# A change to a kernel

A Trainium2 kernel in raw Bass. Each change is traced through the code before it is run; then its result is given, and at the end why.

## The inputs

From the reference program:

~~~python
kernel_name = 'mk_vit_tower_cls_d1_tok_img768_r4_37ea9d'
~~~

The reference program's inputs, by name, type and shape:

~~~text
x: float32 [8, 3, 128, 128]
cls_tok: float32 [1, 1, 192]
L0_tok_patch_w: float32 [192, 3, 16, 16]
L0_tok_patch_b: float32 [192]
L0_tok_ln_g: float32 [192]
L0_tok_ln_b: float32 [192]
L0_tok_qkv_w: float32 [192, 576]
L0_tok_qkv_b: float32 [576]
L0_tok_proj_w: float32 [192, 192]
L0_tok_proj_b: float32 [192]
L0_tok_ff1_w: float32 [192, 768]
L0_tok_ff1_b: float32 [768]
L0_tok_ff2_w: float32 [768, 192]
L0_tok_ff2_b: float32 [192]
L0_attn_qkv_w: float32 [576, 192]
L0_attn_proj_w: float32 [192, 192]
L0_attn_proj_b: float32 [192]
L0_attn_rand_matrix: float32 [12, 16, 32]
L0_ffn_norm1_w: float32 [192]
L0_ffn_norm1_b: float32 [192]
L0_ffn_qkv_w: float32 [576, 192]
L0_ffn_qkv_b: float32 [576]
L0_ffn_proj_w: float32 [192, 192]
L0_ffn_proj_b: float32 [192]
L0_ffn_norm2_w: float32 [192]
L0_ffn_norm2_b: float32 [192]
L0_ffn_w_gate: float32 [192, 8]
L0_ffn_W1: float32 [8, 192, 768]
L0_ffn_b1: float32 [8, 768]
L0_ffn_W2: float32 [8, 768, 192]
L0_ffn_b2: float32 [8, 192]
~~~

## The kernel

This version passes the check below. Parts that the changes do not touch are left out, as marked.

~~~python
from contextlib import ExitStack
import numpy as np
import concourse.bass as bass
from concourse import mybir
F32 = mybir.dt.float32
F32R = mybir.dt.float32r
ALU = mybir.AluOpType
ACT = mybir.ActivationFunctionType
AXX = mybir.AxisListType.X
IMAGES = 8
PATCHES = 64
TOKENS = PATCHES + 1
D = 192
CH = 96
KC = D // CH
HEADS = 12
HD = D // HEADS
PAD = 32
HPC = 128 // PAD
HC = HEADS // HPC
HQ = HEADS // KC
HIDDEN = 768
FC = HIDDEN // 128
EXPERTS = 8
GROUPS = 2
GI = IMAGES // GROUPS
ALL = IMAGES * TOKENS
NG = GI * TOKENS
GATE_ROWS = 104
GATE_TILES = ALL // GATE_ROWS
EPS = 1e-5
DENOM_EPS = 1e-12
FEATURES = 2 * HD
SCALE = float(HD) ** -0.5
# ... lines 35 to 38 left out
def build_tower(nc, dram, out):
    ctx = ExitStack()
    with ctx:
        def sem(name):
            return ctx.enter_context(nc.semaphore(name))
        cursor = [-(-nc.sbuf_base // 64) * 64]
        def reserve(nbytes):
            at = cursor[0]
            cursor[0] += -(-nbytes // 64) * 64
            return at
        def place(name, shape, at, dt=F32):
            return nc.alloc_sbuf_tensor_at(name, shape, dt, offset=at)
        def own(name, shape, dt=F32):
            return place(name, shape, reserve(4 * int(np.prod(shape[1:]))), dt)
# ... lines 53 to 65 left out
        def vec(name, c=None):
            i = 2 * COLS96.index(name)
            return cols96[:, i:i + KC] if c is None else cols96[:, i + c:i + c + 1]
        def place128(name):
            return sum(w for _, w in COLS128[:[n for n, _ in COLS128].index(name)])
        def col(name, j):
            i = place128(name) + j
            return cols128[:, i:i + 1]
        h = own("h", [CH, KC, ALL])
        x2 = own("x2", [CH, KC, ALL])
        xp = own("xp", [CH, KC, ALL])
# ... lines 77 to 86 left out
        id0 = x2
        ffo = nrm
        x1 = xp
        at_s1 = reserve(4 * (2 * KC * HIDDEN + 2 * FC * D))
        tok_off = [at_s1]
        def tok_place(name, shape):
            t = place(name, shape, tok_off[0])
            tok_off[0] += 4 * int(np.prod(shape[1:]))
            return t
# ... lines 96 to 101 left out
        for blk in ("perf", "ffn"):
# ... lines 103 to 152 left out
        xh = own("xh", [CH, KC, ALL], F32R)
        xl = own("xl", [CH, KC, ALL], F32R)
# ... lines 155 to 160 left out
        ps = ctx.enter_context(nc.psum_tensor("ps", [128, 8, 512], F32))
        gates_dram = nc.dram_tensor("gates_by_expert", [EXPERTS, ALL], F32, kind="Internal").ap()
        PS = FC // 2
# ... lines 164 to 200 left out
        x1_hi = sem("x1_hi")
        x1_lo = sem("x1_lo")
# ... lines 203 to 217 left out
        v_ready = sem("v_ready")
        v_taken = sem("v_taken")
# ... lines 220 to 225 left out
        proj_taken = sem("proj_taken")
# ... lines 227 to 271 left out
        out_ready = sem("out_ready")
        stored = sem("stored")
        block = ctx.enter_context(nc.Block())
        def cols(g, tokens):
            return slice(g * GI * tokens, (g + 1) * GI * tokens)
        def mean_bank(n, g):
            return 4 * (n % 2) + 2 * g
        def var_bank(n, g):
            return 4 * (n % 2) + 2 * g + 1
        def proj_bank(p, g, m):
            return 4 * (p % 2) + 2 * g + m
        PATCH0, FF1_0, Q0, K0, PT0, VB, OB = 4, 4, 4, 6, 4, 6, 7
        KLB, PVB, KVB, POB = (0, 7), 1, 2, 3
        @block.sync
        def _(sp):
            def load_patches(i, g):
                k, c = slice(2 * i, 2 * i + 2), cols(g, PATCHES)
                sp.dma_start(patches[:, k, c], dram["patches"][:, k, c]).then_inc(loaded[f"patches{i}_{g}"], 16)
# ... lines 290 to 305 left out
            def first_weights(u, row):
                sp.wait_ge(w1_lo, u)
                sp.dma_start(w1f[:], row(dram["w1"])).then_inc(w1_loaded, 16)
            def second_weights(u, row):
                sp.wait_ge(w2_lo, u)
                sp.dma_start(w2f[:], row(dram["w2"])).then_inc(w2_loaded, 16)
            def next_gates(u, s):
                sp.dma_start(gate_b[s][:], gates_dram[bass.ds(u, 1), :].partition_broadcast(128)
                             ).then_inc(g_loaded[s], 16)
# ... lines 315 to 332 left out
        def _(pool):
# ... lines 334 to 346 left out
            def lo1(s, u):
                pool.wait_ge(w1_hi, u + 1)
                nc.gpsimd.tensor_tensor(w1l[s][:], w1f[:], w1h[s][:].bitcast(F32), ALU.subtract).then_inc(w1_lo, 1)
            def lo2(s, u):
                pool.wait_ge(w2_hi, u + 1)
                nc.gpsimd.tensor_tensor(w2l[s][:], w2f[:], w2h[s][:].bitcast(F32), ALU.subtract).then_inc(w2_lo, 1)
            pool.wait_ge(ffw2_hi, 1)
            nc.gpsimd.tensor_tensor(w2l[0][:], ff2_w[:], w2h[0][:].bitcast(F32), ALU.subtract).then_inc(ffw2_lo, 1)
            pool.wait_ge(ffw1_hi, 1)
            nc.gpsimd.tensor_tensor(w1l[0][:], ff1_w[:], w1h[0][:].bitcast(F32), ALU.subtract).then_inc(ffw1_lo, 1)
            q_half = q_img[0:CH, 0:KC, :]
            pool.wait_ge(q_taken, KC)
            copies(PATCHES, q_half, qS, ffo, s_ready, v_ready, 0, lambda: pool.wait_ge(q_taken, GROUPS * KC))
            lo1(0, 0)
            pool.wait_ge(f_done, 2 * HC)
            copies(TOKENS, q_img[:], fk, nrm, kl_ready, perf_vready, 0, lambda: pool.wait_ge(f_done, 2 * GROUPS * HC))
            for g in range(GROUPS):
                c = cols(g, TOKENS)
# ... lines 365 to 376 left out
            def iteration(u, s, last=False):
                if not last:
                    lo1(1 - s, u + 1)
                lo2(s, u)
# ... lines 381 to 386 left out
        def _(act):
            def squares(n, T, g):
                c = cols(g, T)
                act.wait_ge(ln_xc, GROUPS * n + g + 1)
                if n:
                    act.wait_ge(ln_var, GROUPS * n)
                nc.scalar.activation(sq[:, :, c], xc[:, :, c], ACT.Square).then_inc(ln_sq, 1)
            def twice_scale(n, T, g):
                c = cols(g, T)
                act.wait_ge(ln_var, GROUPS * n + g + 1)
                nc.scalar.activation(rstd2[:, c], ps[0:CH, var_bank(n, g), 0:GI * T], ACT.Ln,
                                     scale=1.0 + EPS, bias=eps_eps_col[:, 0:1]).then_inc(twice_log, 1)
                act.wait_ge(twice_log, g + 1)
                nc.scalar.activation(rstd2[:, c], rstd2[:, c], ACT.Exp, scale=-0.5).then_inc(twice_rstd, 1)
            def scale(n, T, g):
                c, v = cols(g, T), GROUPS * n + g + 1
                act.wait_ge(ln_var, v)
                nc.scalar.activation(rstd[:, c], ps[0:CH, var_bank(n, g), 0:GI * T], ACT.Ln,
                                     bias=eps_col[:, 0:1]).then_inc(ln_log, 1)
                act.wait_ge(ln_log, v)
                nc.scalar.activation(rstd[:, c], rstd[:, c], ACT.Exp, scale=-0.5).then_inc(ln_rstd, 1)
            def gelus(f, g):
                for m in range(FC):
                    t = (f * GROUPS + g) * FC + m
                    act.wait_ge(ff1_ready, t + 1)
                    nc.scalar.activation(hid[:, m, cols(g, PATCHES)], ps[:, FF1_0 + t % 4, 0:GI * PATCHES],
                                         ACT.Gelu_apprx_tanh, bias=col("tok_ff1_b", m)).then_inc(ff1_gelu, 1)
            def take_q(a, T, bias, tiles):
                for i in tiles:
                    g, c = divmod(i, KC)
                    t = a * GROUPS * KC + i
                    act.wait_ge(q_ready, t + 1)
                    nc.scalar.activation(qS[:, c, cols(g, T)], ps[0:CH, Q0 + t % 2, 0:GI * T], ACT.Identity,
                                         bias=vec(bias, c)).then_inc(q_taken, 1)
            def attention(a, T, between=None):
                def exp(b):
                    n = IMAGES * a + b
                    act.wait_ge(sub_done, n + 1)
                    act.wait_ge(pt_ready, n)
                    nc.scalar.activation(eprob[0:T, :, 0:T], prob[0:T, :, 0:T], ACT.Exp,
                                         scale=SCALE).then_inc(exp_done, 1)
                def take_pt(b):
                    n = IMAGES * a + b
                    act.wait_ge(pt_ready, n + 1)
                    half = HEADS // 2
                    for j in range(2):
                        last = nc.scalar.copy(
                            probT[0:T, half * j:half * (j + 1), 0:T],
                            ps[0:T, PT0 + j, 0:half * T].rearrange("p (h t) -> p h t", t=T))
                    last.then_inc(pt_taken, 1)
                def reciprocal(b):
                    n = IMAGES * a + b
                    act.wait_ge(den_ready, n + 1)
                    nc.scalar.activation(lden[:, :, 0:T], den[:, :, 0:T], ACT.Ln).then_inc(den_log, 1)
                    act.wait_ge(den_log, n + 1)
                    nc.scalar.activation(rden[:, :, 0:T], lden[:, :, 0:T], ACT.Exp,
                                         scale=-1.0).then_inc(rden_ready, 1)
                exp(0)
                take_pt(0)
                with act.Fori(1, IMAGES) as b:
                    exp(b)
                    reciprocal(b - 1)
                    take_pt(b)
                if between:
                    between()
                reciprocal(IMAGES - 1)
            def exp_and_log():
                nc.scalar.preload_act_table_set("natural_log_exp_and_others")
# ... lines 455 to 468 left out
            scale(0, PATCHES, 1)
            act.wait_ge(loaded["cols128"], 16)
            for g in range(GROUPS):
                gelus(0, g)
            exp_and_log()
            take_q(0, PATCHES, "tok_q_b", range(GROUPS * KC))
            def round_x1(g):
                act.wait_ge(proj_taken, 2 * (g + 1))
                c = cols(g, PATCHES)
                nc.scalar.copy(xh[:, :, c], x1[:, :, c]).then_inc(x1_hi, 1)
            attention(0, PATCHES, lambda: round_x1(0))
            gelus(1, 0)
            round_x1(1)
            gelus(1, 1)
            exp_and_log()
            act.wait_ge(w1_loaded, 16)
            nc.scalar.copy(w1h[0][:], w1f[:]).then_inc(w1_hi, 1)
            def feature_input(t):
                act.wait_ge(f_ready, t + 1)
                if t >= 2:
                    act.wait_ge(f_done, t - 1)
                nc.scalar.activation(flin[:, t % 2, :], ps[:, t % 4, 0:NG], ACT.Identity,
                                     scale=col("feat_mul", 0), bias=col("feat_add", 0)).then_inc(f_lin, 1)
            squares(1, TOKENS, 0)
            scale(1, TOKENS, 0)
# ... lines 494 to 505 left out
            def take_kv(b):
                act.wait_ge(kv_ready, b + 1)
                for j in range(HPC):
                    r = slice(PAD * j, PAD * (j + 1))
                    last = nc.scalar.activation(
                        kvbd[r, :, r], ps[r, KVB, 0:HC * 128].rearrange("p (c n) -> p c n", c=HC)[:, :, r],
                        ACT.Copy, scale=1.0 / FEATURES)
                last.then_inc(kv_taken, 1)
            def key_features(b, half):
                act.wait_ge(kl_ready, b + 1)
                nc.scalar.activation(kfeat[:, half], ps[0:TOKENS, KLB[half], 0:HC * 128],
                                     ACT.Exp).then_inc(kf_done, 1)
            def take_values(b):
                act.wait_ge(perf_vready, b + 1)
                if not (isinstance(b, int) and b == 0):
                    act.wait_ge(kv_ready, b)
                nc.scalar.copy(vpad[:, :, 0:HD],
                               ps[0:TOKENS, PVB, 0:D].rearrange("p (h d) -> p h d", d=HD)
                               ).then_inc(perf_vtaken, 1)
            def take_out(n, half):
                act.wait_ge(perf_oready, n)
                if not (isinstance(n, int) and n < 3):
                    act.wait_ge(perf_odone, n - 2)
                nc.scalar.copy(o_img[:, half], ps[:, POB, 0:HC * TOKENS].rearrange(
                    "p (c t) -> p c t", t=TOKENS)).then_inc(perf_otaken, 1)
            def sums_reciprocal(n, half):
                act.wait_ge(perf_den, n)
                nc.scalar.activation(rsums[:, half], sums[:, half], ACT.Ln).then_inc(perf_log, 1)
                act.wait_ge(perf_log, n)
                nc.scalar.activation(rsums[:, half], rsums[:, half], ACT.Exp, scale=-1.0).then_inc(perf_rden, 1)
            def perf_step(b, half):
                key_features(b + 1, 1 - half)
                if not (isinstance(b, int) and b == 0):
                    take_out(b, 1 - half)
                take_values(b + 1)
                take_kv(b)
                if not (isinstance(b, int) and b == 0):
                    sums_reciprocal(b, 1 - half)
# ... lines 544 to 558 left out
            scale(2, TOKENS, 0)
            squares(2, TOKENS, 1)
            take_q(1, TOKENS, "ffn_q_b", [0])
            twice_scale(2, TOKENS, 1)
            scale(2, TOKENS, 1)
            take_q(1, TOKENS, "ffn_q_b", range(1, GROUPS * KC))
            attention(1, TOKENS)
            for g in range(GROUPS):
                squares(3, TOKENS, g)
                scale(3, TOKENS, g)
            act.wait_ge(gchain, 8)
            nc.scalar.activation(gates[:], logit[:], ACT.Exp).then_inc(gexp, 1)
            def hi1(s, u):
                act.wait_ge(w1_loaded, 16 * (u + 1))
                nc.scalar.copy(w1h[s][:], w1f[:]).then_inc(w1_hi, 1)
            def hi2(s, u):
                act.wait_ge(w2_loaded, 16 * (u + 1))
                nc.scalar.copy(w2h[s][:], w2f[:]).then_inc(w2_hi, 1)
            def rounded(u, m):
                t = FC * u + m
                act.wait_ge(gated, t + 1)
                nc.scalar.copy(hh[:, m, :], gh[m % 2][:]).then_inc(h_hi, 1)
            def gelu(u, m):
                t = FC * u + m
                act.wait_ge(e1_ready, t + 1)
                p = 2 * (m % 2)
                nc.scalar.activation(hg[:, m, :].rearrange("p (g t) -> p g t", g=GROUPS), ps[:, p:p + 2, 0:NG],
                                     ACT.Gelu, bias=cols128[:, bass.ds(place128("b1") + t, 1)]).then_inc(e1_gelu, 1)
            def iteration(u, s, first=False, last=False):
                for m in range(FC):
                    if not first:
                        rounded(u - 1, m)
                    gelu(u, m)
                    if m == 1 and not last:
                        hi1(1 - s, u + 1)
                    if m == 3:
                        hi2(s, u)
# ... lines 596 to 605 left out
        def _(dve):
            def centre_tokens(n, T, src, g):
                dve.wait_ge(ln_mean, GROUPS * n + g + 1)
                mean = ps[0:CH, mean_bank(n, g), 0:GI * T].unsqueeze(1).to_broadcast([CH, KC, GI * T])
                c = cols(g, T)
                nc.vector.tensor_tensor(xc[:, :, c], src[:, :, c], mean, ALU.subtract).then_inc(ln_xc, 1)
            def scale_tokens(n, T, g, dst=z, by=rstd, ready=ln_rstd, turn=None):
                dve.wait_ge(ready, GROUPS * n + g + 1 if turn is None else turn)
                dve.wait_ge(ln_xc, GROUPS * n + g + 1)
                c = cols(g, T)
                nc.vector.tensor_tensor(dst[:, :, c], xc[:, :, c], by[:, c].unsqueeze(1).to_broadcast(
                    [CH, KC, GI * T]), ALU.mult).then_inc(ln_z, 1)
            def affine(n, g, w, b, dst, done):
                dve.wait_ge(ln_z, GROUPS * n + g + 1)
                for c in range(KC):
                    last = nc.vector.tensor_scalar(dst[:, c, cols(g, TOKENS)], z[:, c, cols(g, TOKENS)],
                                                   vec(w, c), vec(b, c), ALU.mult, ALU.add)
                last.then_inc(done, 1)
            def take_k(a, T, bias, tiles):
                for i in tiles:
                    g, c = divmod(i, KC)
                    t = a * GROUPS * KC + i
                    dve.wait_ge(k_ready, t + 1)
                    nc.vector.scalar_tensor_tensor(
                        kbd[:, c, :, cols(g, T)],
                        ps[0:CH, K0 + t % 2, 0:GI * T].unsqueeze(1).to_broadcast([CH, HQ, GI * T]),
                        vec(bias, c),
                        headmask[:].unsqueeze(2).to_broadcast([CH, HQ, GI * T]),
                        ALU.add, ALU.mult).then_inc(k_taken, 1)
            shuffle = [HD + i % HD for i in range(PAD)]
            def attention(a, T, blk, between):
                first = IMAGES * a
                def take_v(n):
                    dve.wait_ge(v_ready, n + 1)
                    nc.vector.tensor_tensor(vpad[0:T, :, 0:HD],
                                            ps[0:T, VB, 0:D].rearrange("p (h d) -> p h d", d=HD),
                                            v_bias[blk][0:T], ALU.add).then_inc(v_taken, 1)
                def centre(n, half):
                    dve.wait_ge(s_ready, n + 1)
                    sc = ps[0:T, 2 * half:2 * half + KC, 0:HQ * T].rearrange("p c (h t) -> p c h t", t=T)
                    nc.vector.tensor_reduce(rowmax[0:T, half].rearrange("p (c h) -> p c h", c=KC), sc,
                                            AXX, ALU.max).then_inc(max_ready, 1)
                    dve.wait_ge(max_ready, n + 1)
                    if not (isinstance(n, int) and n == 0):
                        dve.wait_ge(exp_done, n)
                    m = rowmax[0:T, half].rearrange("p (c h) -> p c h", c=KC).unsqueeze(3).to_broadcast(
                        [T, KC, HQ, T])
                    nc.vector.tensor_tensor(
                        prob[0:T, :, 0:T].rearrange("p (c h) t -> p c h t", c=KC), sc, m,
                        ALU.subtract).then_inc(sub_done, 1)
                def normalise(n1):
                    dve.wait_ge(consts_set, 4)
                    dve.wait_ge(o_ready, n1)
                    o = ps[:, OB, 0:HC * T].rearrange("p (c t) -> p c t", t=T)
                    nc.vector.stream_shuffle(den[:, :, 0:T], o, shuffle).then_inc(den_ready, 1)
                    dve.wait_ge(rden_ready, n1)
                    nc.vector.tensor_tensor(oT[:, :, bass.ds((n1 - first - 1) * T, T)], o, rden[:, :, 0:T],
                                            ALU.mult).then_inc(o_done, 1)
                centre(first, 0)
                centre(first + 1, 1)
                take_v(first)
                with dve.Fori(first + 1, first + IMAGES - 1, 2) as n:
                    centre(n + 1, 0)
                    normalise(n)
                    take_v(n)
                    centre(n + 2, 1)
                    normalise(n + 1)
                    take_v(n + 1)
                normalise(first + IMAGES - 1)
                take_v(first + IMAGES - 1)
                between()
                normalise(first + IMAGES)
            def take_proj(p, T, g, m, fn):
                dve.wait_ge(proj_ready, 4 * p + 2 * g + m + 1)
                fn(m, cols(g, T), ps[0:CH, proj_bank(p, g, m), 0:GI * T]).then_inc(proj_taken, 1)
            nc.vector.memset(vpad[:], 1.0).then_inc(consts_set, 1)
            nc.vector.memset(eps_eps_col[:], EPS * EPS)
# ... lines 683 to 706 left out
            def take_ff2(f, g, m, fn):
                dve.wait_ge(ff2_ready, 4 * f + 2 * g + m + 1)
                fn(g, m, cols(g, PATCHES), ps[0:CH, 2 * g + m, 0:GI * PATCHES]).then_inc(ff2_taken, 1)
            def split_hidden(f, g):
                for m in range(FC):
                    t, c = (f * GROUPS + g) * FC + m, cols(g, PATCHES)
                    dve.wait_ge(ff1_gelu, t + 1)
                    nc.vector.tensor_copy(hh[:, m, c], hid[:, m, c]).then_inc(hid_hi, 1)
                    dve.wait_ge(hid_hi, t + 1)
                    nc.vector.tensor_tensor(hl[:, m, c], hid[:, m, c], hh[:, m, c].bitcast(F32),
                                            ALU.subtract).then_inc(hid_lo, 1)
            dve.wait_ge(loaded["ff2_w"], 16)
            nc.vector.tensor_copy(w2h[0][:], ff2_w[:]).then_inc(ffw2_hi, 1)
# ... lines 720 to 723 left out
                for m in range(KC):
                    take_ff2(0, g, m, lambda g, m, c, p: nc.vector.tensor_scalar(
                        ffo[:, m, c], p, vec("tok_ff2_b", m), None, ALU.add))
            dve.wait_ge(loaded["headmask"], 16)
            take_k(0, PATCHES, "tok_k_b", range(GROUPS * KC))
            def take_tok_proj(g, m):
                take_proj(0, PATCHES, g, m, lambda m, c, p: nc.vector.scalar_tensor_tensor(
                    x1[:, m, c], p, vec("tok_proj_b", m), id0[:, m, c], ALU.add, ALU.add))
            def first_half(take):
                take(0, 0)
                take(0, 1)
            def rest_of_x1(g):
                dve.wait_ge(x1_hi, g + 1)
                c = cols(g, PATCHES)
                nc.vector.tensor_tensor(xl[:, :, c], x1[:, :, c], xh[:, :, c].bitcast(F32),
                                        ALU.subtract).then_inc(x1_lo, 1)
            def first_x1():
                first_half(take_tok_proj)
                rest_of_x1(0)
            dve.wait_ge(loaded["tok_v_bias"], 16)
            attention(0, PATCHES, "tok", first_x1)
            take_tok_proj(1, 0)
            take_tok_proj(1, 1)
            rest_of_x1(1)
            h_img = h[:].rearrange("p k (b t) -> p k b t", t=TOKENS)
            nc.vector.tensor_copy(h_img[:, :, :, 0],
                                  vec("cls").unsqueeze(2).to_broadcast([CH, KC, IMAGES])).then_inc(cls_set, 1)
            def take_tokens(g, m):
                take_ff2(1, g, m, lambda g, m, c, p: nc.vector.scalar_tensor_tensor(
                    h_img[:, m, GI * g:GI * (g + 1), 1:TOKENS], p.rearrange("p (b t) -> p b t", t=PATCHES),
                    vec("tok_ff2_b", m), x1[:, m, c].rearrange("p (b t) -> p b t", t=PATCHES),
                    ALU.add, ALU.add))
            def feature(t):
                g, c = divmod(t, 2 * HC)
                dve.wait_ge(f_lin, t + 1)
                dst = fq if c < HC else fk
                nc.vector.tensor_tensor(dst[:, c % HC, cols(g, TOKENS)], flin[:, t % 2, :],
                                        ps[:, t % 4, 0:NG], ALU.mult).then_inc(f_done, 1)
# ... lines 762 to 775 left out
            def spread_sums(n, half):
                dve.wait_ge(perf_otaken, n)
                if not (isinstance(n, int) and n == 1):
                    dve.wait_ge(perf_den, n - 1)
                if not (isinstance(n, int) and n < 3):
                    dve.wait_ge(perf_odone, n - 2)
                nc.vector.tensor_scalar(clamped[:], o_img[:, half], DENOM_EPS, None, ALU.max
                                        ).then_inc(clamp_done, 1)
                dve.wait_ge(consts_set, 4)
                dve.wait_ge(clamp_done, n)
                nc.vector.stream_shuffle(sums[:, half], clamped[:], shuffle).then_inc(perf_den, 1)
            def normalise(n, half):
                dve.wait_ge(perf_rden, n)
                if not (isinstance(n, int) and n == 1):
                    dve.wait_ge(perf_odone, n - 1)
                nc.vector.tensor_tensor(better[:], sums[:, half], rsums[:, half], ALU.mult).then_inc(perf_prod, 1)
                dve.wait_ge(perf_prod, n)
                nc.vector.scalar_tensor_tensor(better[:], better[:], 2.0, rsums[:, half], ALU.subtract,
                                               ALU.mult).then_inc(perf_better, 1)
                dve.wait_ge(perf_better, n)
                nc.vector.scalar_tensor_tensor(oT[:, :, bass.ds((n - 1) * TOKENS, TOKENS)], better[:], -1.0,
                                               o_img[:, half], ALU.mult, ALU.mult).then_inc(perf_odone, 1)
            def take_perf_proj(g, m):
                take_proj(1, TOKENS, g, m, lambda m, c, p: nc.vector.scalar_tensor_tensor(
                    h[:, m, c], p, vec("perf_proj_b", m), h[:, m, c], ALU.add, ALU.add))
# ... lines 801 to 807 left out
                normalise(n + 1, 0)
            spread_sums(IMAGES - 1, 0)
            normalise(IMAGES - 2, 1)
            normalise(IMAGES - 1, 0)
            first_half(take_perf_proj)
            spread_sums(IMAGES, 1)
            normalise(IMAGES, 1)
            def scale_twice(g):
                scale_tokens(2, TOKENS, g, z, rstd2, twice_rstd, g + 1)
                affine(2, g, "n1_w", "n1_b", nrm, aff)
            centre_tokens(2, TOKENS, h, 0)
            take_perf_proj(1, 0)
            take_perf_proj(1, 1)
            scale_twice(0)
            centre_tokens(2, TOKENS, h, 1)
            take_k(1, TOKENS, "ffn_k_b", [0])
            scale_twice(1)
            take_k(1, TOKENS, "ffn_k_b", range(1, GROUPS * KC))
            def take_ffn_proj(g, m):
                if g == m == 0:
                    dve.wait_ge(x2_ready, GROUPS)
                take_proj(2, TOKENS, g, m, lambda m, c, p: nc.vector.scalar_tensor_tensor(
                    xp[:, m, c], p, vec("ffn_proj_b", m), x2[:, m, c], ALU.add, ALU.add))
            dve.wait_ge(loaded["ffn_v_bias"], 16)
            attention(1, TOKENS, "ffn", lambda: first_half(take_ffn_proj))
            centre_tokens(3, TOKENS, xp, 0)
            take_ffn_proj(1, 0)
            take_ffn_proj(1, 1)
            for g in range(GROUPS):
                scale_tokens(3, TOKENS, g)
                affine(3, g, "n2_w", "n2_b", nrm, aff)
                affine(3, g, "n2_w", "n2_b", xh, xh_ready)
                if g == 0:
                    centre_tokens(3, TOKENS, xp, 1)
            nc.vector.tensor_tensor(h[:], h[:], xp[:], ALU.add).then_inc(base_ready, 1)
            steps = [0]
            def step(ins):
                steps[0] += 1
                ins.then_inc(gchain, 1)
                dve.wait_ge(gchain, steps[0])
            TT, EE = GATE_TILES, EXPERTS
# ... lines 849 to 877 left out
            def gate(t, m, s):
                dve.wait_ge(e1_gelu, t + 1)
                nc.vector.tensor_tensor(gh[m % 2][:], hg[:, m, :], gate_b[s][:], ALU.mult).then_inc(gated, 1)
            def iteration(u, s, turn, last=False):
                for m in range(FC):
                    t = FC * u + m
# ... lines 884 to 891 left out
                    nc.vector.tensor_tensor(hl[:, m, :], gh[m % 2][:], hh[:, m, :].bitcast(F32),
                                            ALU.subtract).then_inc(h_lo, 1)
            dve.wait_ge(g0_taken, GROUPS)
            gate(0, 0, 0)
# ... lines 896 to 908 left out
        def _(pe):
            def product(dst, pairs):
                for i, (lhsT, rhs) in enumerate(pairs):
                    last = nc.tensor.matmul(dst, lhsT, rhs, start=i == 0, stop=i == len(pairs) - 1)
                return last
            def means(n, T, src, g):
                product(ps[0:CH, mean_bank(n, g), 0:GI * T],
                        [(mean_w[:], src[:, k, cols(g, T)]) for k in range(KC)]).then_inc(ln_mean, 1)
            def variances(n, T, g):
                pe.wait_ge(ln_sq, GROUPS * n + g + 1)
                product(ps[0:CH, var_bank(n, g), 0:GI * T],
                        [(mean_w[:], sq[:, k, cols(g, T)]) for k in range(KC)]).then_inc(ln_var, 1)
            def then_layernorm(n, T, src, tile, taken, turns, early=False, filler=None):
                def first_means():
                    pe.wait_ge(taken, turns[0])
                    means(n, T, src, 0)
                if early:
                    first_means()
                    tile(1, 0)
                    variances(n, T, 0)
                    tile(1, 1)
                else:
                    tile(1, 0)
                    first_means()
                    tile(1, 1)
                    variances(n, T, 0)
                pe.wait_ge(taken, turns[1])
                means(n, T, src, 1)
                if filler:
                    filler()
                variances(n, T, 1)
            def split_pairs(wh, wl, w, src, c):
                return [pair for k in range(src[0].shape[1]) for pair in
                        ((wh[:, k, w], src[0][:, k, c]), (wh[:, k, w], src[1][:, k, c]),
                         (wl[:, k, w], src[0][:, k, c]))]
            def ff1_tile(f, g, m, pairs):
                i = g * FC + m
                t = f * GROUPS * FC + i
                if i >= 4:
                    pe.wait_ge(ff1_gelu, t - 3)
                product(ps[:, FF1_0 + t % 4, 0:GI * PATCHES], pairs).then_inc(ff1_ready, 1)
            def first_ff1_tile(g, m):
                ff1_tile(0, g, m, [(ff1_w[:, k, m * 128:(m + 1) * 128], id0[:, k, cols(g, PATCHES)])
                                   for k in range(KC)])
            def second_ff1_tile(g, m):
                ff1_tile(1, g, m, split_pairs(w1h[0], w1l[0], slice(m * 128, (m + 1) * 128), (xh, xl),
                                              cols(g, PATCHES)))
            def ff2_tile(f, g, m):
                pe.wait_ge(hid_lo, (f * GROUPS + g + 1) * FC)
                product(ps[0:CH, 2 * g + m, 0:GI * PATCHES],
                        split_pairs(w2h[0], w2l[0], slice(m * CH, (m + 1) * CH), (hh, hl),
                                    cols(g, PATCHES))).then_inc(ff2_ready, 1)
            def queries_keys(a, blk, T, src, tiles):
                for i in tiles:
                    g, c = divmod(i, KC)
                    t = a * GROUPS * KC + i
                    if i >= 2:
                        pe.wait_ge(q_taken, t - 1)
                        pe.wait_ge(k_taken, t - 1)
                    for w, bank, done in ((wq, Q0 + t % 2, q_ready), (wk, K0 + t % 2, k_ready)):
                        product(ps[0:CH, bank, 0:GI * T],
                                [(w[blk][:, k, c * CH:(c + 1) * CH], src[:, k, cols(g, T)])
                                 for k in range(KC)]).then_inc(done, 1)
            def attention(a, k, T, blk):
                first = IMAGES * a
                def scores(n, half):
                    pe.wait_ge(q_copied, n + IMAGES * (k - a) + 1)
                    if not (isinstance(n, int) and n < first + 2):
                        pe.wait_ge(sub_done, n - 1)
                    for c in range(KC):
                        last = nc.tensor.matmul(
                            ps[0:T, 2 * half + c, 0:HQ * T].rearrange("p (h t) -> p h t", t=T),
                            q_img[0:CH, c, 0:T], kbd[:, c, :, bass.ds((n - first) * T, T)],
                            start=True, stop=True)
                    last.then_inc(s_ready, 1)
                def vals(n):
                    pe.wait_ge(x_copied, n + IMAGES * (k - a) + 1)
                    if not (isinstance(n, int) and n == 0):
                        pe.wait_ge(v_taken, n)
                    product(ps[0:T, VB, 0:D],
                            [(x_img[:, c, 0:T], wv[blk][:, c, :]) for c in range(KC)]).then_inc(v_ready, 1)
# ... lines 990 to 999 left out
                def output_free(n1):
                    if not (isinstance(n1, int) and n1 == 1):
                        pe.wait_ge(o_done, n1 - 1)
                def weigh(n1):
                    pe.wait_ge(consts_set, 1)
                    pe.wait_ge(pt_taken, n1)
                    pe.wait_ge(v_taken, n1)
                    for i in range(HEADS):
                        c, j = divmod(i, HPC)
                        last = nc.tensor.matmul(ps[PAD * j:PAD * (j + 1), OB, c * T:(c + 1) * T],
                                                vpad[0:T, i, :], probT[0:T, i, 0:T], start=True, stop=True)
                    last.then_inc(o_ready, 1)
                def step(n, half, last=False):
                    if not last:
                        scores(n + 1, half)
                    output_free(n)
                    vals(n)
                    weigh(n)
                    transposes(n)
# ... lines 1019 to 1023 left out
                transposes(first)
                step(first + 1, 0)
                with pe.Fori(first + 2, first + IMAGES - 2, 2) as n:
                    step(n, 1)
                    step(n + 1, 0)
                step(first + IMAGES - 2, 1)
                step(first + IMAGES - 1, 0, last=True)
                pe.wait_ge(o_done, first + GI)
                project(k, blk, T, 0, 0)
                project(k, blk, T, 0, 1)
                output_free(first + IMAGES)
                weigh(first + IMAGES)
            def project(p, blk, T, g, m):
                product(ps[0:CH, proj_bank(p, g, m), 0:GI * T],
                        [(wo[blk][:, c, m * CH:(m + 1) * CH], oT[:, c, cols(g, T)])
                         for c in range(HC)]).then_inc(proj_ready, 1)
            def have(*names):
                for name in names:
                    pe.wait_ge(loaded[name], 16)
            def patch_sums(i, g):
                for m in range(KC):
                    for k in range(2 * i, 2 * i + 2):
                        last = nc.tensor.matmul(ps[0:CH, PATCH0 + 2 * g + m, 0:GI * PATCHES],
                                                patch_w[:, k, m * CH:(m + 1) * CH],
                                                patches[:, k, cols(g, PATCHES)], start=k == 0, stop=k == FC - 1)
                    if i == PS - 1:
                        last.then_inc(patch_ready, 1)
# ... lines 1051 to 1077 left out
            have("tok_wq", "tok_wk", "tok_wv", "tok_wo", "ident", "cols128")
            for g in range(GROUPS):
                pe.wait_ge(ff2_taken, 2 * (g + 1))
                queries_keys(0, "tok", PATCHES, ffo, range(KC * g, KC * (g + 1)))
            attention(0, 0, PATCHES, "tok")
            pe.wait_ge(ffw1_lo, 1)
            pe.wait_ge(x1_lo, 1)
            for m in range(3):
                second_ff1_tile(0, m)
            pe.wait_ge(o_done, IMAGES)
            project(0, "tok", PATCHES, 1, 0)
            project(0, "tok", PATCHES, 1, 1)
            for m in range(3, FC):
                second_ff1_tile(0, m)
            pe.wait_ge(x1_lo, 2)
            for m in range(FC):
                second_ff1_tile(1, m)
            ff2_tile(1, 0, 0)
            ff2_tile(1, 0, 1)
            have("perf_wq", "perf_wk", "rand_w", "perf_wv", "perf_wo")
            def feature_product(t):
                g, c = divmod(t, 2 * HC)
                if t >= 4:
                    pe.wait_ge(f_done, t - 3)
                w = wq["perf"] if c < HC else wk["perf"]
                o = (c % HC) * 128
                product(ps[:, t % 4, 0:NG], [(w[:, k, o:o + 128], nrm[:, k, cols(g, TOKENS)])
                                             for k in range(KC)]).then_inc(f_ready, 1)
            def first_features():
                pe.wait_ge(ln_z, GROUPS + 1)
                feature_product(0)
                feature_product(1)
# ... lines 1110 to 1124 left out
            def key_logits(b, half):
                pe.wait_ge(q_copied, IMAGES + b + 1)
                if not (isinstance(b, int) and b < 2):
                    pe.wait_ge(kf_done, b - 1)
                for c in range(HC):
                    last = nc.tensor.matmul(ps[0:TOKENS, KLB[half], c * 128:(c + 1) * 128], q_img[:, c, :],
                                            rand_w[:, c, :], start=True, stop=True)
                last.then_inc(kl_ready, 1)
            def perf_values(b):
                pe.wait_ge(x_copied, IMAGES + b + 1)
                if not (isinstance(b, int) and b == 0):
                    pe.wait_ge(perf_vtaken, b)
                product(ps[0:TOKENS, PVB, 0:D],
                        [(x_img[:, c], wv["perf"][:, c, :]) for c in range(KC)]).then_inc(perf_vready, 1)
# ... lines 1139 to 1146 left out
            def perf_out(n):
                pe.wait_ge(kv_taken, n)
                if not (isinstance(n, int) and n == 1):
                    pe.wait_ge(perf_otaken, n - 1)
                for c in range(HC):
                    last = nc.tensor.matmul(ps[:, POB, c * TOKENS:(c + 1) * TOKENS], kvbd[:, c, :],
                                            qT[:, c, bass.ds((n - 1) * TOKENS, TOKENS)],
                                            start=True, stop=True)
                last.then_inc(perf_oready, 1)
            pe.wait_ge(f_done, 2 * GROUPS * HC)
            key_logits(0, 0)
            perf_values(0)
            def perf_step(b, half, last=False):
                if not last:
                    key_logits(b + 1, 1 - half)
                    perf_values(b + 1)
                if not (isinstance(b, int) and b == 0):
                    perf_out(b)
                keys_values(b, half)
            perf_step(0, 0)
            pe.wait_ge(qf_done, GROUPS * HC)
            perf_step(1, 1)
            with pe.Fori(2, IMAGES - 2, 2) as b:
                perf_step(b, 0)
                perf_step(b + 1, 1)
            perf_step(IMAGES - 2, 0)
            perf_step(IMAGES - 1, 1, last=True)
            pe.wait_ge(perf_odone, GI)
            project(1, "perf", TOKENS, 0, 0)
            project(1, "perf", TOKENS, 0, 1)
            perf_out(IMAGES)
            have("ffn_wq", "ffn_wk", "ffn_wv", "ffn_wo", "w_gate", "b2")
            def first_queries_keys():
                pe.wait_ge(aff, 1)
                queries_keys(1, "ffn", TOKENS, nrm, [0])
            def last_perf_proj(g, m):
                pe.wait_ge(perf_odone, IMAGES)
                project(1, "perf", TOKENS, g, m)
            then_layernorm(2, TOKENS, h, last_perf_proj, proj_taken, (6, 8), early=True,
                           filler=first_queries_keys)
            queries_keys(1, "ffn", TOKENS, nrm, range(1, KC))
            pe.wait_ge(aff, GROUPS)
            queries_keys(1, "ffn", TOKENS, nrm, range(KC, GROUPS * KC))
            attention(1, 2, TOKENS, "ffn")
            def logits(tiles):
                for t in tiles:
                    last = product(ps[0:GATE_ROWS, 4, t * EXPERTS:(t + 1) * EXPERTS],
                                   [(nrm[:, k, t * GATE_ROWS:(t + 1) * GATE_ROWS], w_gate[:, k, :])
                                    for k in range(KC)])
                return last
            def first_logits():
                pe.wait_ge(aff, GROUPS + 1)
                logits(range(NG // GATE_ROWS))
            def last_ffn_proj(g, m):
                pe.wait_ge(o_done, 2 * IMAGES)
                project(2, "ffn", TOKENS, g, m)
            then_layernorm(3, TOKENS, xp, last_ffn_proj, proj_taken, (10, 12), early=True,
                           filler=first_logits)
            pe.wait_ge(aff, 2 * GROUPS)
            logits(range(NG // GATE_ROWS, GATE_TILES)).then_inc(gl_ready, 1)
            def gates_by_expert():
                pe.wait_ge(gchain, 13)
                for t in range(GATE_TILES):
                    bank, o = (5, t * GATE_ROWS) if t < 4 else (6, 0)
                    last = nc.tensor.transpose(ps[0:EXPERTS, bank, o:o + GATE_ROWS], gates[:, t, :],
                                               ident[0:GATE_ROWS, 0:GATE_ROWS])
                last.then_inc(gt_ready, 1)
            def first_gates():
                pe.wait_ge(gt_taken, 2)
                for g in range(GROUPS):
                    nc.tensor.matmul(ps[:, 4 + 3 * g, 0:NG], ones_row[:], gates_T[0:1, cols(g, TOKENS)],
                                     start=True, stop=True).then_inc(g0_ready, 1)
            def second_biases():
                pe.wait_ge(g0_taken, GROUPS)
                for g in range(GROUPS):
                    for m in range(KC):
                        nc.tensor.matmul(ps[0:CH, 4 + 2 * g + m, 0:NG], b2[:, m * CH:(m + 1) * CH],
                                         gates_T[:, cols(g, TOKENS)], start=True, stop=False)
            def first_layer(u, s, m):
# ... lines 1226 to 1236 left out
                last.then_inc(e1_ready, 1)
            def second_layer(u, s, m, last_expert=False):
                pe.wait_ge(h_lo, FC * u + m + 1)
                for g in range(GROUPS):
# ... lines 1241 to 1280 left out
def positions():
    p = np.arange(PATCHES, dtype=np.float32)[:, None]
    i = np.arange(D // 2, dtype=np.float32)[None, :]
    angle = (p / np.power(np.float32(10000.0), np.float32(2.0) * i / np.float32(D))).astype(np.float32)
    table = np.zeros((PATCHES, D), np.float32)
    table[:, 0::2] = np.sin(angle)
    table[:, 1::2] = np.cos(angle)
    return table
def layout(a):
    def rows(w, part):
        return w.reshape(-1, part, w.shape[-1]).transpose(1, 0, 2)
    def twice(w):
        w = w.reshape(D, HEADS, HD)
        return rows(np.concatenate([w, w], axis=2).reshape(D, HEADS * PAD), CH)
    def pad_rows(w):
        out = np.zeros((HEADS, PAD, D), np.float32)
        out[:, :HD] = w.reshape(HEADS, HD, D)
        return rows(out.reshape(HEADS * PAD, D), 128)
# ... lines 1299 to 1304 left out
    for blk, w, p in (("tok", a["L0_tok_qkv_w"], a["L0_tok_proj_w"]),
                      ("perf", a["L0_attn_qkv_w"].T, a["L0_attn_proj_w"].T),
                      ("ffn", a["L0_ffn_qkv_w"].T, a["L0_ffn_proj_w"].T)):
# ... lines 1308 to 1327 left out
    for blk, bias in (("tok", a["L0_tok_qkv_b"]), ("ffn", a["L0_ffn_qkv_b"])):
# ... lines 1329 to 1335 left out
    for blk, bias in (("tok", a["L0_tok_qkv_b"]), ("ffn", a["L0_ffn_qkv_b"])):
# ... lines 1337 to 1346 left out
def kernel(**inputs):
# ... lines 1348 to 1351 left out
    for name, v in layout({k: np.asarray(v) for k, v in inputs.items()}).items():
        arrays[f"in_{name}"] = v
        dram[name] = nc.dram_tensor(f"in_{name}", v.shape, F32, kind="ExternalInput").ap()
    out = nc.dram_tensor("out_tokens", (CH, KC, ALL), F32, kind="ExternalOutput").ap()
# ... lines 1356 to 1359 left out
~~~

## The check

Each version is built for the chip and then run in the instruction-level simulator with its race detector on. The run must end, and the outputs must be finite and agree with the reference within bounds. A version can fail by a data race, a semaphore race, a deadlock, NaN or inf, wrong values, a read of memory that it has not written, or a refusal by the build. The simulator fills memory that was never written with NaN and refuses most reads of bytes that still belong to an earlier tile. The race detector takes semaphore waits and drains, with what follows from them, as order. Queue order serves between TensorE's matmuls and transposes, except in the row-tile case below; on another engine it does not order a compute instruction's write after an earlier compute instruction's read, whatever the distance. It also counts as data races, when nothing orders them, two engines on one PSUM bank and 32-partition quadrant, reads included; two matmuls from different row tiles of one tiling mode into one bank and quadrant; and two Pool instructions in which different Q7 cores both read or both write the same 16 partitions, the cores being counted from each operand's start partition. A wait on an engine's compute instruction covers its earlier compute instructions. Most reads of SBUF or PSUM bytes last written under another tensor's name are refused, padding included.

## Change 1, to the kernel above

~~~diff
--- before.py
+++ after.py
@@ -275,11 +275,11 @@
         def cols(g, tokens):
             return slice(g * GI * tokens, (g + 1) * GI * tokens)
         def mean_bank(n, g):
-            return 4 * (n % 2) + 2 * g
+            return (0, 2, 4, 6, 0, 2, 2, 6)[GROUPS * n + g]
         def var_bank(n, g):
-            return 4 * (n % 2) + 2 * g + 1
+            return mean_bank(n, g) + 1
         def proj_bank(p, g, m):
-            return 4 * (p % 2) + 2 * g + m
+            return (0, 2, 4, 6, 0, 4)[GROUPS * p + g] + m
         PATCH0, FF1_0, Q0, K0, PT0, VB, OB = 4, 4, 4, 6, 4, 6, 7
         KLB, PVB, KVB, POB = (0, 7), 1, 2, 3
         @block.sync
@@ -472,13 +472,8 @@
                 gelus(0, g)
             exp_and_log()
             take_q(0, PATCHES, "tok_q_b", range(GROUPS * KC))
-            def round_x1(g):
-                act.wait_ge(proj_taken, 2 * (g + 1))
-                c = cols(g, PATCHES)
-                nc.scalar.copy(xh[:, :, c], x1[:, :, c]).then_inc(x1_hi, 1)
-            attention(0, PATCHES, lambda: round_x1(0))
+            attention(0, PATCHES)
             gelus(1, 0)
-            round_x1(1)
             gelus(1, 1)
             exp_and_log()
             act.wait_ge(w1_loaded, 16)
@@ -562,10 +557,10 @@
             twice_scale(2, TOKENS, 1)
             scale(2, TOKENS, 1)
             take_q(1, TOKENS, "ffn_q_b", range(1, GROUPS * KC))
-            attention(1, TOKENS)
-            for g in range(GROUPS):
-                squares(3, TOKENS, g)
-                scale(3, TOKENS, g)
+            attention(1, TOKENS, lambda: squares(3, TOKENS, 0))
+            scale(3, TOKENS, 0)
+            squares(3, TOKENS, 1)
+            scale(3, TOKENS, 1)
             act.wait_ge(gchain, 8)
             nc.scalar.activation(gates[:], logit[:], ACT.Exp).then_inc(gexp, 1)
             def hi1(s, u):
@@ -633,7 +628,7 @@
                         headmask[:].unsqueeze(2).to_broadcast([CH, HQ, GI * T]),
                         ALU.add, ALU.mult).then_inc(k_taken, 1)
             shuffle = [HD + i % HD for i in range(PAD)]
-            def attention(a, T, blk, between):
+            def attention(a, T, blk, first_outputs, between):
                 first = IMAGES * a
                 def take_v(n):
                     dve.wait_ge(v_ready, n + 1)
@@ -671,8 +666,9 @@
                     centre(n + 2, 1)
                     normalise(n + 1)
                     take_v(n + 1)
+                first_outputs()
+                take_v(first + IMAGES - 1)
                 normalise(first + IMAGES - 1)
-                take_v(first + IMAGES - 1)
                 between()
                 normalise(first + IMAGES)
             def take_proj(p, T, g, m, fn):
@@ -727,24 +723,23 @@
             dve.wait_ge(loaded["headmask"], 16)
             take_k(0, PATCHES, "tok_k_b", range(GROUPS * KC))
             def take_tok_proj(g, m):
+                v, c = 2 * g + m + 1, cols(g, PATCHES)
                 take_proj(0, PATCHES, g, m, lambda m, c, p: nc.vector.scalar_tensor_tensor(
                     x1[:, m, c], p, vec("tok_proj_b", m), id0[:, m, c], ALU.add, ALU.add))
+                nc.vector.scalar_tensor_tensor(
+                    xh[:, m, c], ps[0:CH, proj_bank(0, g, m), 0:GI * PATCHES], vec("tok_proj_b", m),
+                    id0[:, m, c], ALU.add, ALU.add).then_inc(x1_hi, 1)
+                dve.wait_ge(proj_taken, v)
+                dve.wait_ge(x1_hi, v)
+                nc.vector.tensor_tensor(xl[:, m, c], x1[:, m, c], xh[:, m, c].bitcast(F32),
+                                        ALU.subtract).then_inc(x1_lo, 1)
             def first_half(take):
                 take(0, 0)
                 take(0, 1)
-            def rest_of_x1(g):
-                dve.wait_ge(x1_hi, g + 1)
-                c = cols(g, PATCHES)
-                nc.vector.tensor_tensor(xl[:, :, c], x1[:, :, c], xh[:, :, c].bitcast(F32),
-                                        ALU.subtract).then_inc(x1_lo, 1)
-            def first_x1():
-                first_half(take_tok_proj)
-                rest_of_x1(0)
             dve.wait_ge(loaded["tok_v_bias"], 16)
-            attention(0, PATCHES, "tok", first_x1)
+            attention(0, PATCHES, "tok", lambda: first_half(take_tok_proj), lambda: None)
             take_tok_proj(1, 0)
             take_tok_proj(1, 1)
-            rest_of_x1(1)
             h_img = h[:].rearrange("p k (b t) -> p k b t", t=TOKENS)
             nc.vector.tensor_copy(h_img[:, :, :, 0],
                                   vec("cls").unsqueeze(2).to_broadcast([CH, KC, IMAGES])).then_inc(cls_set, 1)
@@ -811,11 +806,11 @@
             normalise(IMAGES - 1, 0)
             first_half(take_perf_proj)
             spread_sums(IMAGES, 1)
+            centre_tokens(2, TOKENS, h, 0)
             normalise(IMAGES, 1)
             def scale_twice(g):
                 scale_tokens(2, TOKENS, g, z, rstd2, twice_rstd, g + 1)
                 affine(2, g, "n1_w", "n1_b", nrm, aff)
-            centre_tokens(2, TOKENS, h, 0)
             take_perf_proj(1, 0)
             take_perf_proj(1, 1)
             scale_twice(0)
@@ -829,8 +824,8 @@
                 take_proj(2, TOKENS, g, m, lambda m, c, p: nc.vector.scalar_tensor_tensor(
                     xp[:, m, c], p, vec("ffn_proj_b", m), x2[:, m, c], ALU.add, ALU.add))
             dve.wait_ge(loaded["ffn_v_bias"], 16)
-            attention(1, TOKENS, "ffn", lambda: first_half(take_ffn_proj))
-            centre_tokens(3, TOKENS, xp, 0)
+            attention(1, TOKENS, "ffn", lambda: first_half(take_ffn_proj),
+                      lambda: centre_tokens(3, TOKENS, xp, 0))
             take_ffn_proj(1, 0)
             take_ffn_proj(1, 1)
             for g in range(GROUPS):
@@ -918,18 +913,15 @@
                 pe.wait_ge(ln_sq, GROUPS * n + g + 1)
                 product(ps[0:CH, var_bank(n, g), 0:GI * T],
                         [(mean_w[:], sq[:, k, cols(g, T)]) for k in range(KC)]).then_inc(ln_var, 1)
-            def then_layernorm(n, T, src, tile, taken, turns, early=False, filler=None):
-                def first_means():
-                    pe.wait_ge(taken, turns[0])
-                    means(n, T, src, 0)
-                if early:
-                    first_means()
+            def then_layernorm(n, T, src, tile, taken, turns, begun=False, filler=None):
+                if begun:
+                    variances(n, T, 0)
                     tile(1, 0)
-                    variances(n, T, 0)
                     tile(1, 1)
                 else:
                     tile(1, 0)
-                    first_means()
+                    pe.wait_ge(taken, turns[0])
+                    means(n, T, src, 0)
                     tile(1, 1)
                     variances(n, T, 0)
                 pe.wait_ge(taken, turns[1])
@@ -969,7 +961,7 @@
                         product(ps[0:CH, bank, 0:GI * T],
                                 [(w[blk][:, k, c * CH:(c + 1) * CH], src[:, k, cols(g, T)])
                                  for k in range(KC)]).then_inc(done, 1)
-            def attention(a, k, T, blk):
+            def attention(a, k, T, blk, between=None):
                 first = IMAGES * a
                 def scores(n, half):
                     pe.wait_ge(q_copied, n + IMAGES * (k - a) + 1)
@@ -1027,10 +1019,12 @@
                     step(n, 1)
                     step(n + 1, 0)
                 step(first + IMAGES - 2, 1)
-                step(first + IMAGES - 1, 0, last=True)
                 pe.wait_ge(o_done, first + GI)
                 project(k, blk, T, 0, 0)
                 project(k, blk, T, 0, 1)
+                step(first + IMAGES - 1, 0, last=True)
+                if between:
+                    between()
                 output_free(first + IMAGES)
                 weigh(first + IMAGES)
             def project(p, blk, T, g, m):
@@ -1081,7 +1075,7 @@
                 queries_keys(0, "tok", PATCHES, ffo, range(KC * g, KC * (g + 1)))
             attention(0, 0, PATCHES, "tok")
             pe.wait_ge(ffw1_lo, 1)
-            pe.wait_ge(x1_lo, 1)
+            pe.wait_ge(x1_lo, KC)
             for m in range(3):
                 second_ff1_tile(0, m)
             pe.wait_ge(o_done, IMAGES)
@@ -1089,7 +1083,7 @@
             project(0, "tok", PATCHES, 1, 1)
             for m in range(3, FC):
                 second_ff1_tile(0, m)
-            pe.wait_ge(x1_lo, 2)
+            pe.wait_ge(x1_lo, 2 * KC)
             for m in range(FC):
                 second_ff1_tile(1, m)
             ff2_tile(1, 0, 0)
@@ -1170,11 +1164,13 @@
                 perf_step(b, 0)
                 perf_step(b + 1, 1)
             perf_step(IMAGES - 2, 0)
-            perf_step(IMAGES - 1, 1, last=True)
             pe.wait_ge(perf_odone, GI)
             project(1, "perf", TOKENS, 0, 0)
+            perf_step(IMAGES - 1, 1, last=True)
             project(1, "perf", TOKENS, 0, 1)
             perf_out(IMAGES)
+            pe.wait_ge(proj_taken, 4 + KC)
+            means(2, TOKENS, h, 0)
             have("ffn_wq", "ffn_wk", "ffn_wv", "ffn_wo", "w_gate", "b2")
             def first_queries_keys():
                 pe.wait_ge(aff, 1)
@@ -1182,12 +1178,15 @@
             def last_perf_proj(g, m):
                 pe.wait_ge(perf_odone, IMAGES)
                 project(1, "perf", TOKENS, g, m)
-            then_layernorm(2, TOKENS, h, last_perf_proj, proj_taken, (6, 8), early=True,
+            then_layernorm(2, TOKENS, h, last_perf_proj, proj_taken, (6, 8), begun=True,
                            filler=first_queries_keys)
             queries_keys(1, "ffn", TOKENS, nrm, range(1, KC))
             pe.wait_ge(aff, GROUPS)
             queries_keys(1, "ffn", TOKENS, nrm, range(KC, GROUPS * KC))
-            attention(1, 2, TOKENS, "ffn")
+            def first_group_means():
+                pe.wait_ge(proj_taken, 8 + KC)
+                means(3, TOKENS, xp, 0)
+            attention(1, 2, TOKENS, "ffn", first_group_means)
             def logits(tiles):
                 for t in tiles:
                     last = product(ps[0:GATE_ROWS, 4, t * EXPERTS:(t + 1) * EXPERTS],
@@ -1200,7 +1199,7 @@
             def last_ffn_proj(g, m):
                 pe.wait_ge(o_done, 2 * IMAGES)
                 project(2, "ffn", TOKENS, g, m)
-            then_layernorm(3, TOKENS, xp, last_ffn_proj, proj_taken, (10, 12), early=True,
+            then_layernorm(3, TOKENS, xp, last_ffn_proj, proj_taken, (10, 12), begun=True,
                            filler=first_logits)
             pe.wait_ge(aff, 2 * GROUPS)
             logits(range(NG // GATE_ROWS, GATE_TILES)).then_inc(gl_ready, 1)
~~~

### Trace

1. The diff, in order.
 - `mean_bank` becomes the table (0,2,4,6,0,2,2,6)[2n+g]; `var_bank` is that plus 1; `proj_bank` is (0,2,4,6,0,4)[2p+g]+m.
 - ACT: `round_x1` is removed; attention(1) gets `squares(3, TOKENS, 0)` as `between`.
 - DVE attention: `first_outputs` and `take_v` now precede `normalise(first + IMAGES - 1)`. `take_tok_proj` writes x1, xh and xl per tile, with `x1_hi` and `x1_lo` counted per tile.
 - DVE: `centre_tokens(2,…,0)` moves before `normalise(IMAGES, 1)`; `centre_tokens(3,…,0)` becomes `between`.
 - PE: `begun` layernorms; projections move before the last `step`/`perf_step`; `means` of group 0 moves before the last `weigh` or follows `perf_out(IMAGES)`; `x1_lo` waits become KC and 2*KC.

2. Banks. Old: mean n=0: 0,2; n=1: 4,6; n=2: 0,2; n=3: 4,6. New: n=2 g=0 uses 0/1, g=1 2/3; n=3 g=0 uses 2/3, g=1 6/7. Projections: p=0: g0 0,1; g1 2,3. p=1: g0 4,5; g1 6,7. p=2: g0 0,1; g1 4,5 (previously 2,3). Only the p=2 g=1 and n=3 g=0 banks change.

3. PE tail of attention: `step(first+IMAGES-2, 1)` calls scores(first+7, half 1), output_free(first+6), vals(first+6), weigh(first+6), transposes(first+6). Half 1 uses banks 2,3; half 0 uses 0,1. Now `project(k,blk,T,0,0/1)` writes banks 0,1 before the last step. Banks 0,1 last held scores(first+6, 0), read by DVE centre(first+6, 0). Is that read complete? `o_done >= first+GI` is image first+3 only. What else has PE waited on by then? The last step had `pt_taken` for n1 = first+6 and so on: weigh(n1) consumes image n1-1, that is first+5. Then `transposes(first+6)` follows; its lines are left out, but it must read eprob of image first+6 after `exp_done`, which ACT raises after `sub_done >= first+7`, that is after centre(first+6). The printed `transposes(first)` before step(first+1) fits transposing image first. Scores(first+7) itself waits `sub_done >= first+6`, which covers centre(first+5) only. So the ordering of project over centre(first+6) rests on the transposes' wait, left out. The transposes need eprob, written by `exp(b)` after `sub_done`; a wait such as `exp_done >= n+1` there, or another order after `exp`, is what any correct passing version needs before reading eprob. That gives the order on banks 0,1, whose read by DVE ended before `sub_done`.

4. DVE order for the same stretch. Fori n = first+1, +3, +5 (end first+7): the last trip does centre(first+6,0), normalise(first+5), take_v(first+5), centre(first+7,1), normalise(first+6), take_v(first+6). Here normalise takes n1, counted from one. Then `first_outputs` waits `proj_ready`, then take_v(first+7), then normalise(first+7). PE: vals(first+7) is in step(first+7), after project. Does anything PE needs before project come from DVE after first_outputs? step(first+6): scores(first+7) needs sub_done first+6; output_free(first+6) needs o_done first+5, done in the Fori; vals(first+6) needs v_taken first+6, which is take_v(first+5), done; weigh(first+6) needs v_taken first+6, done; transposes(first+6) need ACT. Then project needs o_done first+4. DVE passes. No cycle.

5. After project PE runs step(first+7, last): output_free(first+7) needs o_done first+6, done by normalise(first+6). vals(first+7) needs v_taken first+7: take_v(first+6), done. weigh(first+7) needs v_taken first+7 and pt_taken first+7. transposes(first+7) need exp. DVE take_v(first+7) writes vpad, which weigh(first+7) reads with values of image first+6. Previously normalise(first+7) waited `o_ready >= first+7` before take_v, so weigh(first+7) was finished before vpad was overwritten. Now take_v(first+7) waits only `v_ready >= first+8`, which is vals(first+7), issued before weigh(first+7) in `step`.

6. Does another line order that write after weigh's read? In the Fori, normalise(n) precedes take_v(n): normalise(first+1) waits o_ready first+1, i.e. weigh(first+1) that reads values of image first, then take_v(first+1) overwrites. So normalise is the guard, and vpad is a single buffer: `vpad[0:T, :, 0:HD]` has no half index. The swap removes the guard. For a=0: take_v(7) waits v_ready 8; vals(7) increments v_ready to 8; weigh(7) follows on PE, waiting pt_taken 7 and v_taken 7.

7. Could DVE's other waits cover it? Before take_v(7): first_outputs waits proj_ready 2, issued before step(7), so earlier than weigh(7). Its x1_hi and proj_taken waits are DVE's own. Nothing mentions o_ready 7. Could weigh(7) be stopped from reading the later values? Its `v_taken >= 7` is a lower bound, so 8 passes as well. PE queue order puts weigh(7) after vals(7), not before, and take_v(7) starts on completion of vals(7). Thus vpad is written by DVE while PE's twelve matmuls read it: an unordered write after read, and on a timing where the write precedes weigh's start, wrong values.

8. Could vals(7) be placed after weigh(7)? The printed `step` is scores, output_free, vals, weigh, transposes. The order is explicit. Reordering in hardware only pulls weight loads forward, so no help. Since vpad is the stationary operand here (`vpad[0:T, i, :]` as lhsT), the loads read it as they run.

9. Remaining places. xh by DVE: an F32R output as affine already writes; both PSUM reads stay on DVE, one PSUM input each, and xl waits on both. The inner `proj_taken >= v` signal means 1..4, matched. proj_taken precedes the xh read of the bank, so a later PE user of banks 0–3 waiting only on proj_taken could overrun the second read; PE `x1_lo` KC and 2*KC cover banks for the tok projections before ff2.
 Deadlock at ACT attention(1): squares(3,…,0) waits ln_xc 7 and ln_var 6. DVE between gives ln_xc 7 after `means(3)`, which PE issues before the last weigh; reciprocal follows. `ln_var` 6 came earlier. PE's means(3) waits proj_taken 10, raised by first_outputs. No cycle.
 Bank 2 for means(3): scores(first+7,1) there was read by centre(first+7); transposes(first+7) gives the order by the same reasoning as step 3.

10. Perf part: project(1,…,0,0) on bank 4 is moved before perf_step(7). The perf steps' banks are KVB 2, KLB 0/7, POB 3, and PVB 1; bank 4 is free of these. means(2) in bank 0 follows key_logits(6, 0)'s reader, already passed through keys_values. The DVE centre(2,0) waits ln_mean 5, after perf_out(8), whose inputs do not depend on normalise(8). No loop appears.

11. Ranking: the vpad overwrite in both attentions is the one fault found, with the first instance at image 7 of the token attention. The detector works on order rather than timing, so the pair take_v(7) against weigh(7) is expected to be reported as a data race on SBUF, ahead of any value comparison. Whether the simulated timing also corrupts values matters less, since the race is met first.

Verdict before the run: it fails with a data race (chance of passing: 4 in 100).

### Result

The version failed with a data race.

~~~text
RaceCondition: Single-core race (core 0)
WRITE(vpad_105) without proper synchronization with prior op READ(vpad_105) which is PE instruction #339, but this WRITE is only synchronized with PE instructions through #338.
Prior Instruction I-2149 :  PE Matmult wait:S[v_taken]>=7 out=[dt.float32@ps_set+3584:[[4096, 32], [1, 64]]] in=[dt.float32@probT_96_set:[[780, 64], [1, 64]], dt.float32@vpad_105_set:[[384, 64], [1, 32]]] start_tensor_calc=True stop_tensor_calc=True tile_size=(64, 32) tile_position=(0, 0) 
Current Instruction I-1144 : DVE TensorTensor wait:S[v_ready]>=8 out=[dt.float32@vpad_105_set:[[384, 64], [32, 12], [1, 16]]] in=[dt.float32@ps_set+3072:[[4096, 64], [1, 192]], dt.float32@tok_v_bias_59_set:[[192, 64], [1, 192]]] op=AluOpType.add  update:S[v_taken]++1
Prior Instruction Traceback:
  File
~~~

## Trying a fix

Steps 5 and 6 found this. DVE I-1144 is take_v(7), released by v_ready 8; PE #339, I-2149, is weigh(7)'s first read of vpad, while the write is ordered only through #338. A repair must restore normalise's o_ready 7 wait before take_v; first_outputs can stay ahead.

~~~diff
--- before.py
+++ after.py
@@ -668,6 +668,6 @@
                     take_v(n + 1)
                 first_outputs()
+                normalise(first + IMAGES - 1)
                 take_v(first + IMAGES - 1)
-                normalise(first + IMAGES - 1)
                 between()
                 normalise(first + IMAGES)
~~~

The wait for o_ready 7, or 15 in the second attention, covers all twelve matmuls of weigh before vpad is rewritten. PE reaches that weigh without the later take_v, and its final weigh still gets v_taken 8 or 16, so no cycle is added. The early projections and means keep their places. The remaining risk is a second fault hidden behind this race, such as a buffer overlap or a wait in left-out lines; the printed bank orders look sound. Chance of passing: 87 in 100.

The patched version passed the check.

The pass confirms that the order cures this race; the patched version was not run on a chip. The order it puts back between these two calls is the one that the kernel had before the change. It gives up only the early `take_v`: the projections, means and xh lines stay. "A repair must restore normalise's o_ready 7 wait" is too strong: a separate wait on `o_ready` ahead of `take_v`, where the early call stands, would supply the same order.

## Why change 1 failed

The rule is the check's own: a semaphore wait on an engine's compute instruction covers its compute instructions up to the one waited on, so a wait on `vals` does not cover the `weigh` issued after it. Before the change, `normalise(first + IMAGES - 1)` stood ahead of `take_v` and waited for that `weigh`.

A chip is exposed too: the Trainium skill's architecture overview says engines run in parallel and synchronise only through semaphores, so the values of image 6 in `vpad` could be replaced by those of image 7 (not run).

The trace in hindsight. Steps 5 to 8 decided it, with the right pair, buffer and semaphore values. Step 1 is loose: of the perf projections only `project(1, "perf", TOKENS, 0, 0)` moves ahead of the last `perf_step`.

Step 3's counts hold on recount, but it is false that the order on banks 0,1 "rests on the transposes' wait, left out": `output_free(first+6)` waits `o_done` first+5, raised by `normalise(first+5)`, which DVE issues after `centre(first+6, 0)`, and a wait on an engine's compute instruction covers its earlier compute instructions. Bank 2 in step 9 does not need that wait either: `means(3)` waits `proj_taken` 10, raised by `first_outputs`, which DVE issues after `centre(first+7, 1)`.

Step 10's "already passed through keys_values" leans on left-out `keys_values`, but the order it states holds: `perf_out(IMAGES)`, issued before `means(2)`, waits `kv_taken` 8, and ACT's `perf_step` issues `key_features(b + 1, …)` before `take_kv(b)`. The patched version keeps the projections, `means` and xh lines unchanged, and it passed, which agrees.

To carry over. When a wait-bearing call is swapped with a write on the same engine, check whether its wait was what kept the write behind another engine's read of the same bytes; a wait on the producer of the new data does not cover a reader issued after it.
